# A change to a kernel

A Trainium2 kernel in raw Bass. Each change is traced through the code before it is run; then its result is given, and at the end why.

## The inputs

From the reference program:

~~~python
kernel_name = 'mk_dlrm_tower_d1_rec_r8_594f99'
~~~

The reference program's inputs, by name, type and shape:

~~~text
dense_ctx: float32 [1024, 16]
ids: int32 [1024, 39]
tbl_0: float32 [125000, 16]
tbl_1: float32 [125000, 16]
tbl_2: float32 [1000, 16]
tbl_3: float32 [1250, 16]
tbl_4: float32 [125000, 16]
tbl_5: float32 [1250, 16]
tbl_6: float32 [12500, 16]
tbl_7: float32 [1000, 16]
tbl_8: float32 [125000, 16]
tbl_9: float32 [12500, 16]
tbl_10: float32 [125000, 16]
tbl_11: float32 [1250, 16]
tbl_12: float32 [1250, 16]
tbl_13: float32 [125000, 16]
tbl_14: float32 [1000, 16]
tbl_15: float32 [12500, 16]
tbl_16: float32 [1000, 16]
tbl_17: float32 [12500, 16]
tbl_18: float32 [12500, 16]
tbl_19: float32 [1000, 16]
tbl_20: float32 [1000, 16]
tbl_21: float32 [125000, 16]
tbl_22: float32 [12500, 16]
tbl_23: float32 [125000, 16]
tbl_24: float32 [12500, 16]
tbl_25: float32 [125000, 16]
tbl_26: float32 [1000, 16]
tbl_27: float32 [125000, 16]
tbl_28: float32 [1250, 16]
tbl_29: float32 [12500, 16]
tbl_30: float32 [12500, 16]
tbl_31: float32 [1000, 16]
tbl_32: float32 [1000, 16]
tbl_33: float32 [12500, 16]
tbl_34: float32 [1250, 16]
tbl_35: float32 [125000, 16]
tbl_36: float32 [1250, 16]
tbl_37: float32 [12500, 16]
tbl_38: float32 [1250, 16]
W_top1: float32 [272, 512]
b_top1: float32 [512]
W_top2: float32 [512, 256]
b_top2: float32 [256]
W_top3: float32 [256, 1]
L0_rec_W0: float32 [128, 1521]
L0_rec_W1: float32 [128, 4992]
~~~

## The kernel

This version passes the check below.

~~~python
from contextlib import ExitStack
import concourse.bass as bass
import numpy as np
from concourse import mybir
F32 = mybir.dt.float32
F32R = mybir.dt.float32r
BF16 = mybir.dt.bfloat16
I32 = mybir.dt.int32
ALU = mybir.AluOpType
ACT = mybir.ActivationFunctionType
B, FIELDS, D, H = 1024, 39, 16, 128
HID1, HID2 = 512, 256
P = 128
BANK = 512
TILES = B // P
COLS = P * D
SHIFTS = 3
CH = SHIFTS * FIELDS
NCH = -(-(FIELDS // 2 + 1) // SHIFTS)
UNITS = 2 * NCH
HALF = COLS // 2
GRP = P // D
QUARTERS = COLS // BANK
GROUPS = BANK // P
FE = FIELDS + 1
A_AT, E_AT = 0, CH
DT = BANK * 2 // P
KT1, MT1 = 3, HID1 // P
MT2 = HID2 // P
NS, NB, NP, NX = 3, 4, 4, 2
HIGH_LEAD = 2
OWN_LAG = 3
TURN_BEFORE = ("h1a", 0)
A_BEFORE = ("h2", 0)
A2_BEFORE = ("ecols", 1)
SPLIT_LEAD = 1
FIRST_LEAD = 1
AFTER_A_UNIT = {"z2": "g15", "g8": "x1t2", "h1a": "z2", "h2": "h1b", "y": "h2"}
PREPARE = ("turn0", "turn1", "a0", "a1", "a2", "a3")
LAST_PIECE = {"h1a": MT1 // 2 - 1, "h1b": MT1 // 2 - 1, "h2": MT2 - 1}
def beside_units():
    def turn(q):
        return [(f"x1t{q}", 0, 2 * BANK)]
    def interact(q):
        return [(f"g{q * GROUPS + g}", 0, 4 * GRP * FE) for g in range(GROUPS)]
    def ecols(q):
        return [("ecols", q, P)]
    def dense(piece, outs, depth):
        return [(piece, m, 4 * depth * P) for m in range(outs)]
    work = ecols(3) + turn(2) + turn(3) + interact(2) + interact(3)
    work += [("z2", f, 4 * P) for f in range(FIELDS)]
    work += dense("h1a", MT1 // 2, KT1) + ecols(0) + dense("h1b", MT1 // 2, KT1) + turn(0)
    work += dense("h2", MT2, MT1) + ecols(1) + turn(1) + dense("y", 1, MT2)
    work += interact(0) + ecols(2) + interact(1)
    for before, pieces, w in ((TURN_BEFORE, PREPARE[:2], DT * P), (A_BEFORE, PREPARE[2:4], BANK),
                              (A2_BEFORE, PREPARE[4:], BANK)):
        at = next(n for n, (*piece, _) in enumerate(work) if tuple(piece) == before)
        work[at:at] = [(piece, 0, w) for piece in pieces]
    total, at, u, least, units = sum(w for *_, w in work), 0, 0, {}, [[] for _ in range(UNITS)]
    for piece, n, w in work:
        u = max(u, (at + w // 2) * UNITS // total, least.get(AFTER_A_UNIT.get(piece), -1) + 1)
        units[u].append((piece, n))
        least[piece] = u
        at += w
    return units
def first_units():
    units = [[] for _ in range(UNITS)]
    for u, pieces in FIRST.items():
        units[u] = pieces
    return units
FIRST = {8: [("ecols", 0), ("x1t0", 0)],
         10: [(piece, 0) for piece in PREPARE],
         11: [("ecols", 1), ("x1t1", 0)] + [(f"g{n}", 0) for n in range(GROUPS)],
         12: [("ecols", 2)],
         13: [(f"g{n}", 0) for n in range(GROUPS, 2 * GROUPS)]}
BESIDE, BESIDE_FIRST = beside_units(), first_units()
OF_THIS_TILE = (("x1t0", 0), ("x1t1", 0), ("ecols", 0), ("ecols", 1), ("ecols", 2)) + tuple(
    (f"g{n}", 0) for n in range(2 * GROUPS))
def unit_of(piece, n=0):
    return next(u for u in range(UNITS) if (piece, n) in BESIDE[u])
class Step:
    def __init__(self, i, t, kind="full"):
        self.i, self.t = i, t
        self.layer0 = kind != "tail"
        self.previous = kind != "first"
        self.following = kind in ("first", "full")
        self.order = self.scalar_uses()
        self.before = OPENING_USES if kind == "first" else (
            OPENING_USES + FIRST_USES + (t - 1) * FULL_USES + i * (2 * FULL_USES) if kind != "tail" else
            OPENING_USES + FIRST_USES + (TILES - 2) * FULL_USES + FINAL_USES)
        self.first_slot = OPENING_USES if kind == "first" else OPENING_USES + FIRST_USES
    def scalar_uses(self):
        return list(dict.fromkeys(piece for u in range(UNITS) for piece, _ in self.beside(u)
                                  if piece not in ("ecols", "z2")))
    def tile(self, scale, plus):
        return self.i * (2 * scale) + (self.t * scale + plus)
    def beside(self, u):
        return [(piece, n) for piece, n in (BESIDE if self.previous else BESIDE_FIRST)[u]
                if (self.following if piece in PREPARE else
                    self.layer0 if (piece, n) in OF_THIS_TILE else self.previous)]
    def own_blocks_at(self, q):
        return unit_of("ecols", q) + OWN_LAG + (UNITS if q == 3 else 0)
    def split_at(self):
        return next(u for u in range(UNITS) if ("turn0", 0) in self.beside(u)) - (SPLIT_LEAD if self.previous else FIRST_LEAD)
    def count_before(self, use):
        return self.before + (FULL.index(use) + 1 - FULL_USES)
    def count(self, use):
        return self.before + (self.order.index(use) + 1)
    def ring_slot(self, use):
        return (self.first_slot + self.order.index(use)) % NS
def slot(s, u, tiles_on=0):
    return ((s.t + tiles_on) * UNITS + u) % NP
class Opening(Step):
    def __init__(self):
        super().__init__(0, -1, "first")
        self.order, self.before, self.first_slot = PREPARE, 0, 0
OPENING_USES = len(PREPARE)
FIRST_USES = FULL_USES = FINAL_USES = 0
FULL = Step(0, 1).order
FIRST_USES, FULL_USES, FINAL_USES = (len(Step(0, 0, "first").order), len(FULL), len(Step(0, 1, "final").order))
assert FULL_USES % NS == 0 and FINAL_USES % NS == 0
for use in ("g3", "g7"):
    for step in (Step(0, 0, "first"), Step(0, 1, "final")):
        assert step.order[::-1].index(use) >= FULL[::-1].index(use)
def steps(eng, opening, step):
    opening(Opening())
    step(Step(0, 0, "first"))
    with eng.Fori(0, TILES // 2 - 1) as j:
        step(Step(j, 1))
        step(Step(j + 1, 0))
    step(Step(TILES // 2 - 1, 1, "final"))
    step(Step(TILES // 2, 0, "tail"))
def cin_tower(nc, ids, tables, dense_t, w0_ij, w0_ji, w1_t, w_top1, w_top2, w_top3, b_top1, b_top2,
              pick, ident_bf, ident_f, own_rows, out):
    with ExitStack() as ctx:
        def sb(name, shape, dt=F32):
            return ctx.enter_context(nc.sbuf_tensor(name, shape, dt))
        def psum(name, shape):
            return ctx.enter_context(nc.psum_tensor(name, shape, F32))
        def sem(name):
            return ctx.enter_context(nc.semaphore(name))
        pick_sb = sb("pick_sb", [CH, CH + FE], BF16)
        idb = sb("idb", [P, P], BF16)
        idf = sb("idf", [P, P])
        own = sb("own", [P, GRP])
        w0h = sb("w0h", [CH, NCH, H], F32R)
        w0l = sb("w0l", [CH, NCH, H], F32R)
        w1_sb = sb("w1_sb", [H, FIELDS, H])
        wt1 = sb("wt1", [P, KT1, HID1])
        wt2 = sb("wt2", [P, MT1, HID2])
        wt3 = sb("wt3", [P, MT2, P])
        bt1 = sb("bt1", [P, MT1])
        bt2 = sb("bt2", [P, MT2])
        dense_sb = sb("dense_sb", [P, B])
        idx = [sb(f"idx{t}", [P, FIELDS], I32) for t in range(2)]
        emb = [sb(f"emb{t}", [P, FIELDS, D]) for t in range(2)]
        rest = sb("rest", [P, FIELDS, D])
        parts = sb("parts", [P, D, 3, FIELDS], BF16)
        emb_t = [sb(f"emb_t{t}", [CH, P, D], BF16) for t in range(2)]
        opa = [sb(f"opa{t}", [CH, COLS]) for t in range(2)]
        opb = [sb(f"opb{n}", [CH, HALF]) for n in range(NB)]
        prod = [sb(f"prod{n}", [CH, HALF]) for n in range(NP)]
        prod_h = [sb(f"prod_h{n}", [CH, HALF], F32R) for n in range(NP)]
        prod_l = [sb(f"prod_l{n}", [CH, HALF], F32R) for n in range(NP)]
        x1 = sb("x1", [H, COLS])
        x1t = [sb(f"x1t{n}", [P, GROUPS, H]) for n in range(2)]
        ediag = [sb(f"ediag{n}", [P, GROUPS, GRP, FE]) for n in range(2)]
        g_sb = sb("g_sb", [H, FE, P])
        z2 = sb("z2", [H, P])
        h1 = sb("h1", [P, MT1, P])
        h2 = sb("h2", [P, MT2, P])
        y = sb("y", [1, B])
        w0_raw = [prod[n][:, 0:NCH * H].rearrange("p (c h) -> p c h", c=NCH) for n in range(2)]
        w0s = x1[0:CH, 0:NCH * H].rearrange("p (c h) -> p c h", c=NCH)
        x1_ps = psum("x1_ps", [P, COLS])
        s_ps = [psum(f"s_ps{n}", [P, BANK]) for n in range(NS)]
        misc_ps = psum("misc_ps", [P, BANK])
        loads = sem("loads")
        pads_ready = sem("pads_ready")
        w0_sum = sem("w0_sum")
        w0_high = sem("w0_high")
        w0_ready = sem("w0_ready")
        idx_ready = [sem(f"idx_ready{t}") for t in range(2)]
        tile_begun = sem("tile_begun")
        gathered = [sem(f"gathered{t}") for t in range(2)]
        part0_ready = sem("part0_ready")
        rest_ready = sem("rest_ready")
        part1_ready = sem("part1_ready")
        part2_ready = sem("part2_ready")
        s_full = sem("s_full")
        s_drained = sem("s_drained")
        a_ready = [sem(f"a_ready{n}") for n in range(2)]
        b_ready = [sem(f"b_ready{n}") for n in range(NB)]
        multiplied = sem("multiplied")
        high_ready = sem("high_ready")
        low_ready = sem("low_ready")
        unit_done = sem("unit_done")
        x1_ready = sem("x1_ready")
        ecol_full = sem("ecol_full")
        ediag_ready = sem("ediag_ready")
        z2_full = sem("z2_full")
        z2_ready = sem("z2_ready")
        y_stored = sem("y_stored")
        LOADS = [(pick_sb[:, :], pick.bitcast(BF16)), (idb[:, :], ident_bf.bitcast(BF16)),
                 (w0_raw[0], w0_ij), (w0_raw[1], w0_ji),
                 (idf[:, :], ident_f), (own[:, :], own_rows), (w1_sb[:, :, :], w1_t),
                 (wt2[:, :, :], w_top2.rearrange("(k p) n -> p k n", p=P)),
                 (wt3[:, :, :], w_top3.rearrange("(k p) n -> p k n", p=P)),
                 (bt1[:, :], b_top1), (bt2[:, :], b_top2),
                 (wt1[:, 0:2, :], w_top1[0:2 * P].rearrange("(k p) n -> p k n", p=P)),
                 (wt1[0:D, 2, :], w_top1[2 * P:2 * P + D]), (dense_sb[0:D, :], dense_t)]
        PADDED = 2
        block = ctx.enter_context(nc.Block())
        @block.sync
        def _(sp):
            def opening(_):
                for n, (dst, src) in enumerate(LOADS):
                    if n == len(LOADS) - PADDED:
                        sp.wait_ge(pads_ready, 2)
                    sp.dma_start(dst, src).then_inc(loads, 16)
            def step(s):
                if not s.layer0:
                    return
                for u in range(UNITS):
                    half, c = divmod(u, NCH)
                    slot = (s.t * UNITS + u) % NB
                    cols = slice(half * HALF, (half + 1) * HALF)
                    if u == 0:
                        sp.wait_ge(a_ready[0], s.tile(1, 1))
                    sp.wait_ge(multiplied, s.tile(UNITS, u + 1))
                    for k in range(SHIFTS):
                        shift = SHIFTS * c + k
                        sp.dma_start(opb[slot][k * FIELDS:(k + 1) * FIELDS, :],
                                     opa[s.t][shift:shift + FIELDS, cols]).then_inc(b_ready[slot], 16)
            steps(sp, opening, step)
            tail = Step(TILES // 2, 0, "tail")
            sp.wait_ge(s_drained, tail.count("y") + NS)
            sp.dma_start(out, y[:, :]).then_inc(y_stored, 16)
            sp.wait_ge(y_stored, 16)
        @block.gpsimd
        def _(pool):
            nc.gpsimd.dma_start(idx[0][:, :], ids[0]).then_inc(idx_ready[0], 16)
            with pool.Fori(0, TILES // 2) as j:
                for t in range(2):
                    pool.wait_ge(idx_ready[t], j * 16 + 16)
                    pool.wait_ge(rest_ready, j * 2 + (t + 1))
                    pool.sem_inc(tile_begun, 1)
                    for f in range(FIELDS):
                        nc.gpsimd.indirect_dma_start(emb[t][:, f, :], None, tables[f],
                                                     bass.IndirectOffsetOnAxis(idx[t][:, f:f + 1], 0)
                                                     ).then_inc(gathered[t], 16)
                        if f == FIELDS // 2:
                            pool.wait_ge(rest_ready, j * 2 + (t + 2))
                            pool.sem_inc(tile_begun, 1)
                            nc.gpsimd.dma_start(idx[1 - t][:, :], ids[bass.ds(j * 2 + (t + 1), 1)].rearrange(
                                "a p f -> (a p) f")).then_inc(idx_ready[1 - t], 16)
            pool.wait_ge(idx_ready[0], (TILES // 2 + 1) * 16)
        @block.tensor
        def _(pe):
            def ring(s, use):
                pe.wait_ge(s_drained, s.count(use))
                return s_ps[s.ring_slot(use)]
            def await_drained(s, use):
                pe.wait_ge(s_drained, s.count(use) + NS)
            def turn(s, half):
                bank = ring(s, f"turn{half}")[:, :].bitcast(BF16)
                if half == 0:
                    for part in (part0_ready, part1_ready, part2_ready):
                        pe.wait_ge(part, s.tile(1, 2))
                for d in range(DT):
                    mm = nc.tensor.transpose(bank[0:CH, d * P:(d + 1) * P],
                                             parts[:, half * DT + d, :, :].rearrange("p a f -> p (a f)"), idb[:, :])
                mm.then_inc(s_full, 1)
            def quarter(t, q):
                return emb_t[t][:, :, :].rearrange("p b d -> p (b d)")[:, q * BANK:(q + 1) * BANK]
            def operand_a(s, q):
                if q == 0:
                    await_drained(s, "turn1")
                nc.tensor.matmul(ring(s, f"a{q}")[0:CH, :], pick_sb[:, A_AT:A_AT + CH], quarter(1 - s.t if s.t >= 0 else 0, q),
                                 start=True, stop=True).then_inc(s_full, 1)
            def unit(s, u):
                half, c = divmod(u, NCH)
                pe.wait_ge(low_ready, s.tile(UNITS, u + 1))
                if c == 0:
                    pe.wait_ge(x1_ready, s.tile(NX, half + 1))
                n = slot(s, u)
                passes = ((w0h, prod_h[n]), (w0h, prod_l[n]), (w0l, prod_h[n]))
                for k, (w, x) in enumerate(passes):
                    for q in range(2):
                        mm = nc.tensor.matmul(x1_ps[:, half * HALF + q * BANK:half * HALF + (q + 1) * BANK],
                                              w[:, c, :], x[:, q * BANK:(q + 1) * BANK],
                                              start=(c == 0 and k == 0),
                                              stop=(c == NCH - 1 and k == len(passes) - 1))
                mm.then_inc(unit_done, 1)
            def ecols(s, q):
                back = q == 3
                pe.wait_ge(ediag_ready, s.tile(QUARTERS, q + 1 - QUARTERS * back))
                if q == 0 and s.previous:
                    pe.wait_ge(z2_ready, s.tile(1, 0))
                t = 1 - s.t if back else s.t
                for g in range(GROUPS):
                    mm = nc.tensor.matmul(misc_ps[:, g * FE:(g + 1) * FE], quarter(t, q)[:, g * P:(g + 1) * P],
                                          pick_sb[:, E_AT:E_AT + FE], start=True, stop=True)
                mm.then_inc(ecol_full, 1)
            def x1_turn(s, q):
                pe.wait_ge(x1_ready, s.tile(NX, NX + 1 if q < 2 else 2))
                bank = ring(s, f"x1t{q}")
                for g in range(GROUPS):
                    at = (q * GROUPS + g) * P
                    mm = nc.tensor.transpose(bank[:, g * P:(g + 1) * P], x1[:, at:at + P], idf[:, :])
                mm.then_inc(s_full, 1)
            def interact(s, n):
                q, g = divmod(n, GROUPS)
                if g == 0:
                    await_drained(s, f"x1t{q}")
                    pe.wait_ge(ediag_ready, s.tile(QUARTERS, q + 2 - (QUARTERS if q >= 2 else 0)))
                nc.tensor.matmul(ring(s, f"g{n}")[:, 0:GRP * FE], x1t[q % 2][:, g, :],
                                 ediag[q % 2][:, g, :, :].rearrange("p b f -> p (b f)"),
                                 start=True, stop=True).then_inc(s_full, 1)
            def layer1(s, f):
                if f == 0:
                    await_drained(s, f"g{QUARTERS * GROUPS - 1}")
                    pe.wait_ge(ediag_ready, s.tile(QUARTERS, 1))
                mm = nc.tensor.matmul(misc_ps[:, 0:P], w1_sb[:, f, :], g_sb[:, f, :],
                                      start=(f == 0), stop=(f == FIELDS - 1))
                if f == FIELDS - 1:
                    mm.then_inc(z2_full, 1)
            def dense_layer(s, use, w, rows, m, outs, first=0):
                if m == 0:
                    ring(s, use)
                at = (first + m) * P
                for k, x in enumerate(rows):
                    mm = nc.tensor.matmul(s_ps[s.ring_slot(use)][:, m * P:(m + 1) * P], w[:, k, at:at + P], x,
                                          start=(k == 0), stop=(k == len(rows) - 1))
                if m == outs - 1:
                    mm.then_inc(s_full, 1)
            def beside(s, u):
                for piece, n in s.beside(u):
                    if piece == "ecols":
                        ecols(s, n)
                    elif piece == "z2":
                        layer1(s, n)
                    elif piece in ("h1a", "h1b"):
                        if (piece, n) == ("h1a", 0):
                            pe.wait_ge(z2_ready, s.tile(1, 0))
                        dense_layer(s, piece, wt1, (g_sb[:, FIELDS, :], z2[:, :],
                                                    dense_sb[:, bass.ds(s.tile(P, -P), P)]), n, MT1 // 2,
                                    MT1 // 2 * (piece == "h1b"))
                    elif piece == "h2":
                        if n == 0:
                            await_drained(s, "h1b")
                        dense_layer(s, "h2", wt2, [h1[:, k, :] for k in range(MT1)], n, MT2)
                    elif piece == "y":
                        await_drained(s, "h2")
                        dense_layer(s, "y", wt3, [h2[:, k, :] for k in range(MT2)], n, 1)
                    elif piece.startswith("x1t"):
                        x1_turn(s, int(piece[3:]))
                    elif piece.startswith("turn"):
                        turn(s, int(piece[4:]))
                    elif piece.startswith("a"):
                        operand_a(s, int(piece[1:]))
                    elif piece.startswith("g"):
                        interact(s, int(piece[1:]))
            def opening(s):
                pe.sem_inc(unit_done, NP)
                pe.wait_ge(loads, 16 * len(LOADS))
                turn(s, 0)
                turn(s, 1)
                for q in range(QUARTERS):
                    operand_a(s, q)
                pe.wait_ge(w0_ready, 1)
            def step(s):
                for u in range(UNITS):
                    if s.layer0:
                        unit(s, u)
                    beside(s, u)
            steps(pe, opening, step)
        @block.scalar
        def _(act):
            def full(s, use):
                act.wait_ge(s_full, s.count(use))
                return s_ps[s.ring_slot(use)]
            def split(s, n):
                t = 1 - s.t if s.t >= 0 else 0
                if n == 0:
                    whole = s.i + s.t if s.t >= 0 else 0
                    act.wait_ge(gathered[t], whole * (16 * FIELDS) + 16 * FIELDS)
                else:
                    act.wait_ge(rest_ready, s.tile(1, 2 + 2))
                nc.scalar.copy(parts[:, :, n, :], (emb[t] if n == 0 else rest)[:, :, :].rearrange("p f d -> p d f")
                               ).then_inc((part0_ready, part1_ready)[n], 1)
            def turned(s, half):
                t = 1 - s.t if s.t >= 0 else 0
                bank = full(s, f"turn{half}")
                nc.scalar.copy(emb_t[t][:, :, half * DT:(half + 1) * DT].rearrange("p b d -> p d b"),
                               bank[:, :].bitcast(BF16)[0:CH, :].rearrange("p (d b) -> p d b", d=DT)
                               ).then_inc(s_drained, 1)
            def operand_a(s, q):
                t = 1 - s.t if s.t >= 0 else 0
                nc.scalar.copy(opa[t][:, q * BANK:(q + 1) * BANK], full(s, f"a{q}")[0:CH, :]).then_inc(s_drained, 1)
                if q % 2:
                    act.drain().then_inc(a_ready[q // 2], 1)
            def high(s, u, tiles_on=0):
                act.wait_ge(multiplied, s.tile(UNITS, tiles_on * UNITS + u + 1 + NB))
                act.wait_ge(unit_done, s.tile(UNITS, tiles_on * UNITS + u + 1))
                n = slot(s, u, tiles_on)
                nc.scalar.copy(prod_h[n][:, :], prod[n][:, :]).then_inc(high_ready, 1)
            def x1_out(s, half):
                act.wait_ge(unit_done, s.tile(UNITS, (half + 1) * NCH + NP))
                cols = slice(half * HALF, (half + 1) * HALF)
                nc.scalar.copy(x1[:, cols], x1_ps[:, cols]).then_inc(x1_ready, 1)
            def g_out(s, n):
                nc.scalar.copy(g_sb[:, :, n * GRP:(n + 1) * GRP].rearrange("p f b -> p b f"),
                               full(s, f"g{n}")[:, 0:GRP * FE].rearrange("p (b f) -> p b f", b=GRP)
                               ).then_inc(s_drained, 1)
            def relu(s, use, dst, bias, outs, first=0):
                bank = full(s, use)
                for m in range(outs):
                    a = nc.scalar.activation(dst[:, first + m, :], bank[:, m * P:(m + 1) * P], ACT.Relu,
                                             bias=bias[:, first + m:first + m + 1])
                a.then_inc(s_drained, 1)
            def beside(s, u):
                for use, n in s.beside(u):
                    if use == "z2" and n == FIELDS - 1:
                        act.wait_ge(z2_full, s.tile(1, 0))
                        nc.scalar.copy(z2[:, :], misc_ps[:, 0:P]).then_inc(z2_ready, 1)
                    if use not in s.order or n != LAST_PIECE.get(use, 0):
                        continue
                    if use.startswith("x1t"):
                        q = int(use[3:])
                        nc.scalar.copy(x1t[q % 2][:, :, :].rearrange("p g h -> p (g h)"), full(s, use)[:, :]
                                       ).then_inc(s_drained, 1)
                    elif use.startswith("g"):
                        g_out(s, int(use[1:]))
                    elif use.startswith("turn"):
                        turned(s, int(use[4:]))
                    elif use.startswith("a"):
                        operand_a(s, int(use[1:]))
                    elif use == "h1a":
                        relu(s, use, h1, bt1, MT1 // 2)
                    elif use == "h1b":
                        relu(s, use, h1, bt1, MT1 // 2, MT1 // 2)
                    elif use == "h2":
                        relu(s, use, h2, bt2, MT2)
                    elif use == "y":
                        nc.scalar.copy(y[:, bass.ds(s.tile(P, -P), P)], full(s, use)[0:1, 0:P]).then_inc(s_drained, 1)
            def opening(s):
                act.sem_inc(s_drained, NS)
                act.sem_inc(x1_ready, NX)
                split(s, 0)
                split(s, 1)
                act.wait_ge(w0_sum, 1)
                nc.scalar.copy(w0h[:, :, :], w0s).then_inc(w0_high, 1)
                for half in range(2):
                    turned(s, half)
                for q in range(QUARTERS):
                    operand_a(s, q)
                for u in range(HIGH_LEAD):
                    high(s, u, 1)
            def step(s):
                for u in range(UNITS):
                    if s.layer0 and u + HIGH_LEAD < UNITS:
                        high(s, u + HIGH_LEAD)
                    elif s.layer0 and s.following:
                        high(s, u + HIGH_LEAD - UNITS, 1)
                    if s.following and u == s.split_at():
                        split(s, 0)
                    if s.following and u == s.split_at() + 1:
                        split(s, 1)
                    beside(s, u)
                    if s.layer0 and u % NCH == NCH - 1:
                        x1_out(s, u // NCH)
            steps(act, opening, step)
        @block.vector
        def _(dve):
            def split(s, n):
                if n == 0:
                    t = 1 - s.t if s.t >= 0 else 0
                    dve.wait_ge(part0_ready, s.tile(1, 2))
                    nc.vector.tensor_tensor(rest[:, :, :], emb[t][:, :, :],
                                            parts[:, :, 0, :].rearrange("p d f -> p f d"),
                                            ALU.subtract).then_inc(rest_ready, 1)
                else:
                    dve.wait_ge(part1_ready, s.tile(1, 2))
                    nc.vector.tensor_tensor(parts[:, :, 2, :], rest[:, :, :].rearrange("p f d -> p d f"),
                                            parts[:, :, 1, :], ALU.subtract).then_inc(part2_ready, 1)
            def multiply(s, u):
                half, n = u // NCH, s.t * UNITS + u
                if s.previous or u >= NP:
                    dve.wait_ge(low_ready, s.tile(UNITS, u + 1 - NP))
                if u == NCH - NB:
                    dve.wait_ge(a_ready[1], s.tile(1, 1))
                dve.wait_ge(b_ready[n % NB], s.i * (2 * UNITS // NB * 16 * SHIFTS) + (n // NB + 1) * 16 * SHIFTS)
                nc.vector.tensor_tensor(prod[n % NP][:, :], opa[s.t][:, half * HALF:(half + 1) * HALF],
                                        opb[n % NB][:, :], ALU.mult).then_inc(multiplied, 1)
            def low(s, u, tiles_on=0):
                at = tiles_on * UNITS + u
                dve.wait_ge(unit_done, s.tile(UNITS, at + 1))
                dve.wait_ge(high_ready, s.tile(UNITS, at + 1))
                n = slot(s, u, tiles_on)
                nc.vector.tensor_tensor(prod_l[n][:, :], prod[n][:, :], prod_h[n][:, :].bitcast(F32),
                                        ALU.subtract).then_inc(low_ready, 1)
            def own_blocks(s, q, back):
                use = ("g11", "g15", "g3", "g7")[q]
                if back:
                    dve.wait_ge(s_drained, s.count_before(use) + NS)
                elif use in s.order:
                    dve.wait_ge(s_drained, s.count(use) + NS)
                dve.wait_ge(ecol_full, s.tile(QUARTERS, q + 1 - QUARTERS * back))
                shape = [P, GROUPS, GRP, FIELDS]
                cols = misc_ps[:, 0:GROUPS * FE].rearrange("p (g f) -> p g f", g=GROUPS)[:, :, 0:FIELDS]
                nc.vector.tensor_tensor(ediag[q % 2][:, :, :, 0:FIELDS], cols.unsqueeze(2).to_broadcast(shape),
                                        own[:, :].unsqueeze(1).unsqueeze(3).to_broadcast(shape),
                                        ALU.mult).then_inc(ediag_ready, 1)
            def opening(s):
                dve.sem_inc(multiplied, NB)
                dve.sem_inc(rest_ready, 2)
                dve.sem_inc(ediag_ready, 1)
                nc.vector.memset(wt1[:, KT1 - 1, :], 0.0).then_inc(pads_ready, 1)
                nc.vector.memset(dense_sb[:, :], 0.0).then_inc(pads_ready, 1)
                dve.wait_ge(loads, 16 * len(LOADS))
                nc.vector.tensor_tensor(w0s, w0_raw[0], w0_raw[1], ALU.add).then_inc(w0_sum, 1)
                for n in range(2):
                    nc.vector.tensor_copy(ediag[n][:, :, :, FIELDS],
                                          own[:, :].unsqueeze(1).to_broadcast([P, GROUPS, GRP]))
                split(s, 0)
                split(s, 1)
                dve.wait_ge(w0_high, 1)
                nc.vector.tensor_tensor(w0l[:, :, :], w0s, w0h[:, :, :].bitcast(F32),
                                        ALU.subtract).then_inc(w0_ready, 1)
            def step(s):
                for u in range(UNITS):
                    if s.layer0:
                        multiply(s, u)
                    if u:
                        if s.layer0:
                            low(s, u - 1)
                    elif s.previous:
                        low(s, UNITS - 1, -1)
                    for q in range(QUARTERS):
                        back, at = divmod(s.own_blocks_at(q), UNITS)
                        if u == at and (s.previous if back else s.layer0):
                            own_blocks(s, q, back)
                    if s.following and u == s.split_at() + HIGH_LEAD:
                        split(s, 0)
                    if s.following and u == s.split_at() + HIGH_LEAD + 1:
                        split(s, 1)
            steps(dve, opening, step)
def _constants():
    one = 0x3F80
    part_field = np.arange(CH) % FIELDS
    wanted = [np.arange(CH) % FIELDS, np.arange(FE)]
    pick = np.where(part_field[:, None] == np.concatenate(wanted)[None, :], one, 0).astype(np.uint16)
    own_rows = (np.arange(P)[:, None] // D == np.arange(GRP)[None, :]).astype(np.float32)
    return {"pick": pick, "ident_bf": np.where(np.eye(P) == 1, one, 0).astype(np.uint16),
            "ident_f": np.eye(P, dtype=np.float32), "own_rows": own_rows}
def _pair_weights(w0):
    w = w0.reshape(H, FIELDS, FIELDS)
    ij = np.zeros((CH, NCH, H), w0.dtype)
    ji = np.zeros((CH, NCH, H), w0.dtype)
    i = np.arange(FIELDS)
    for t in range(NCH):
        for k in range(SHIFTS):
            s = SHIFTS * t + k
            rows = slice(k * FIELDS, (k + 1) * FIELDS)
            j = (i + s) % FIELDS
            ij[rows, t] = w[:, i, j].T
            if 0 < s < FIELDS // 2:
                ji[rows, t] = w[:, j, i].T
    return ij, ji
def kernel(**inputs):
    import concourse.bacc as bacc
    from concourse.bass_utils import run_bass_kernel_spmd
    a = {k: np.ascontiguousarray(v) for k, v in inputs.items()}
    arrays = {"ids": np.pad(a["ids"], ((0, P), (0, 0))).reshape(TILES + 1, P, FIELDS)}
    arrays |= {f"tbl_{f}": a[f"tbl_{f}"] for f in range(FIELDS)}
    arrays["dense_t"] = np.ascontiguousarray(a["dense_ctx"].T)
    arrays["w0_ij"], arrays["w0_ji"] = _pair_weights(a["L0_rec_W0"])
    arrays["w1_t"] = np.ascontiguousarray(a["L0_rec_W1"].reshape(H, H, FIELDS).transpose(1, 2, 0))
    arrays |= {"w_top1": a["W_top1"], "w_top2": a["W_top2"], "w_top3": np.pad(a["W_top3"], ((0, 0), (0, P - 1))),
               "b_top1": np.ascontiguousarray(a["b_top1"].reshape(MT1, P).T),
               "b_top2": np.ascontiguousarray(a["b_top2"].reshape(MT2, P).T)}
    arrays |= _constants()
    nc = bacc.Bacc("TRN2", target_bir_lowering=False, num_devices=1)
    ap = {k: nc.dram_tensor(k, v.shape, mybir.dt.from_np(v.dtype), kind="ExternalInput").ap()
          for k, v in arrays.items()}
    out = nc.dram_tensor("score", (1, B), F32, kind="ExternalOutput").ap()
    tables = [ap.pop(f"tbl_{f}") for f in range(FIELDS)]
    cin_tower(nc, tables=tables, out=out, **ap)
    r = run_bass_kernel_spmd(nc, [arrays], core_ids=[0])
    return r.results[0]["score"].reshape(B, 1)
~~~

## The check

Each version is built for the chip and then run in the instruction-level simulator with its race detector on. The run must end, and the outputs must be finite and agree with the reference within bounds. A version can fail by a data race, a semaphore race, a deadlock, NaN or inf, wrong values, a read of memory that it has not written, or a refusal by the build. The simulator fills memory that was never written with NaN and refuses most reads of bytes that still belong to an earlier tile.

## Change 1, to the kernel above

~~~diff
--- before.py
+++ after.py
@@ -31,7 +31,7 @@
 HIGH_LEAD = 2
 OWN_LAG = 3
 TURN_BEFORE = ("h1a", 0)
-A_BEFORE = ("h2", 0)
+A_BEFORE = ("h1b", 1)
 A2_BEFORE = ("ecols", 1)
 SPLIT_LEAD = 1
 FIRST_LEAD = 1
~~~

### Trace

1. The single hunk changes `A_BEFORE` from `("h2", 0)` to `("h1b", 1)`. In `beside_units()` the pieces a0 and a1 now stand between h1b piece 0 and h1b piece 1. This touches the `s_ps` ring (NS = 3), `s_full`, `s_drained`, `opa`, `a_ready[0]`, and the order list behind `count` and `ring_slot`.

2. The units follow from the weights. The total is 60416 over 14 units, about 4315.4 per unit. The z2 pieces end at 32384 and turn0/turn1 at 34432 (unit 7). The h1a pieces end at 37504 (unit 8) and ecols 0 at 37632. h1b piece 0 spans 37632..39168, midpoint 38400, unit 8. a0 has midpoint 39424 and a1 39936, both unit 9. h1b piece 1 has midpoint 40960, unit 9. x1t0 has midpoint 42240, unit 9. h2 must come after the unit of h1b, so it lands in unit 10. Every piece remains present, and the h1b pieces are no longer adjacent.

3. Order list: `dict.fromkeys` keeps first appearances, giving h1b, a0, a1, x1t0, h2. With count(h1b) = k, the counts are a0 = k+1, a1 = k+2, x1t0 = k+3, h2 = k+4. The slots are r, r+1, r+2, r, r+1 modulo 3, so x1t0 reuses the bank of h1b. The number of uses is unchanged, and the g3/g7 assertions look only at the tail of the order, so import succeeds.

4. TensorE queue: h1b piece 0 takes its bank through `ring`, without an increment. a0 increments `s_full` to k and a1 to k+1. h1b piece 1 then writes columns 128..255 of bank r and increments to k+2, because `if m == outs - 1: mm.then_inc(s_full, 1)`. Increment order therefore differs from count order.

5. ScalarE queue: `n != LAST_PIECE.get(use, 0)` makes it handle h1b at piece 1, so the order is a0, a1, h1b, x1t0. a0 waits for `s_full` >= k+1, which a1's matmul supplies. a1 waits for k+2, which h1b piece 1 supplies. h1b waits for k, already met. Each read comes after its own matmul, since matmuls complete in program order.

6. Is there a deadlock? a1's ring wait asks `s_drained` >= k+2. The seed of 3 plus k-1 earlier drains gives k+2, so it passes without h1b. h1b piece 1 has no wait of its own. ScalarE then proceeds, and no cycle forms here.

7. Can x1t0 overwrite h1b too early? `pe.wait_ge(s_drained, s.count(use))` asks for k+3. The seed and earlier drains give k+2, and ScalarE's next increment comes from the a0 copy. So a0's drain meets the wait, while the h1b relu is still two ScalarE instructions or more away, behind the a1 copy. TensorE may begin `nc.tensor.transpose(bank[:, g * P:(g + 1) * P], ...)` in bank r while `relu` has yet to read, or is reading, columns 0..255 of that same bank.

8. Could another wait of x1t0 close this? It also waits `x1_ready` for s.tile(2, 3), half 0 of the current tile. `x1_out(s, 0)` runs at the end of unit 6 on ScalarE, before unit 9's relu. `unit(s, 9)` waits only on `low_ready` and precedes all these pieces, and c = 2 there, so it adds no `x1_ready` wait. Nothing orders the relu before the transposes.

9. The consumer of h1 is exposed as well. h2 uses `await_drained(s, "h1b")`, that is `s_drained` >= k+3, again met by a0's drain; its ring wait k+4 is met by a0 plus a1. Unit 10 waits for `low_ready` of unit 10, produced from `high_ready`. ScalarE issues `high(s, 8 + 2)` in unit 8, before the relu, so that wait does not cover `h1[:, 2..3, :]` either.

10. Other effects: a0 still awaits turn1 through `await_drained(s, "turn1")`, in unit 7 and in order. The `"first"` step takes its pieces from `FIRST`, and the `"final"` and `"tail"` steps filter out a0 and a1, so the fault begins in the first full step. `opa` of the other tile is written in unit 9, past that tile's last multiply.

11. Forecast: counters stay monotone and the build should finish. The first full step has an unordered TensorE write against a ScalarE read of one PSUM bank. The Trainium skill's PSUM page calls for semaphore guarding by bank and quadrant, and the guard here counts the wrong drain. Wrong scores could follow, yet the race is met first.

Verdict before the run: it fails with a data race (chance of passing: 4 in 100).

### Result

The version failed with a data race.

~~~text
PsumBankConflict: PSUM bank conflict (core 0): Activation READ(s_ps2) and the earlier PE WRITE(s_ps2) both use PSUM bank 6, partitions 0-31, and nothing orders them: the earlier instruction is PE instruction #309 and engine Activation is only synchronized with PE instructions through #305.
Prior Instruction I-1155 :  PE Matmult out=[dt.float32@s_ps2_set+384:[[512, 128], [1, 128]]] in=[dt.float32@idf_set:[[128, 128], [1, 128]], dt.float32@x1_set+384:[[2048, 128], [1, 128]]] start_tensor_calc=True stop_tensor_calc=True is_transpose=True tile_size=(128, 128) tile_position=(0, 0)  update:S[s_full]++1
Current Instruction I-2311 : ACT Activation wait:S[s_full]>=R[Activation_tmp_2308] out=[dt.float32@h1_set+256:[[512, 128], [1, 128]]] in=[dt.float32@s_ps2_set:[[512, 128], [1, 128]], dt.float32@bt1_set+2:[[4, 128], [1, 1]], 1, 0] func=ActivationFunctionType.Relu 
~~~

## Trying a fix

Step 7 found this: the prior line's transpose (PE #309, `idf`, `s_ps2` column 384) is x1t0's last; the current line's relu (`h1_set+256`, `bt1_set+2`) is h1b's first. `scalar_uses` must rank each use by its last piece, so counts match completion and drain order.

~~~diff
--- before.py
+++ after.py
@@ -92,5 +92,5 @@
     def scalar_uses(self):
         return list(dict.fromkeys(piece for u in range(UNITS) for piece, _ in self.beside(u)
-                                  if piece not in ("ecols", "z2")))
+                                  if piece not in ("ecols", "z2") and _ == LAST_PIECE.get(piece, 0)))
     def tile(self, scale, plus):
         return self.i * (2 * scale) + (self.t * scale + plus)
~~~

The order becomes a0, a1, h1b, x1t0, h2, so the waits of x1t0 and h2 cover a0 and h1b respectively. h1b piece 0 now waits for every earlier use, h1a included; h1a is already issued there and ScalarE needs nothing later from TensorE to drain it, so no cycle forms. The number of uses and the g3/g7 positions stay. A second hidden fault in the moved a0 and a1 is the remaining, small risk. Chance of passing: 92 in 100.

The patched version passed the check.

The pass confirms that the patched order builds, ends and is free of the reported race; it was not run on a chip. The edit cures the fault and keeps a0 and a1 between the h1b pieces. Given up is an overlap: h1b piece 0 now waits for the h1a drain. `A_BEFORE = ("h1b", 0)` would be another place to mend, untried.

## Why change 1 failed

The rule that decides the case is the code's own: `s_drained` counts drains without naming them, so it guards a bank only if drains come in count order. Before the change the h1b pieces stood next to each other, so first-piece and last-piece order agreed.

A chip is exposed too (not run): the Trainium skill's PSUM page says such an overlap in one bank × quadrant raises PSUM_COLLISION with wrong read data.

The trace in hindsight. The forecast of a data race was right. Step 7 decided it, on the count order of steps 3 to 5, and these hold when recounted.

The result agrees with step 8: neither the `x1_ready` wait nor `low_ready` orders the pair. The second fault, in step 9, is that h2 may read `h1` before the relu. No run shows it alone. By the code the patched version closes it as well: h1b's count becomes k+2, so `await_drained(s, "h1b")` asks for k+5, which includes its relu.

To carry over. When a schedule constant moves pieces into a use made of several pieces, compare the order that assigns ring counts (first piece) with the order in which the semaphore is incremented and the bank drained (last piece), and see whose drain meets the next reuse's wait.
